# DLRM top tower: embedding lookups, pairwise dot products, three-layer MLP

A Trainium2 kernel in raw Bass, and a series of changes to it. Each change is traced through the code, then its result is given.

The batch is processed in blocks of 512 samples, four 128-sample tiles each, by hand-synchronised engines. GPSIMD gathers most embedding rows. The `PICKED` tables are instead looked up one block ahead by one-hot matmuls: SP loads `raw` and `ids_row`, ACT and DVE split the table into `tbl_hi` and `tbl_lo`, DVE builds one-hots in a ring of four, and the tensor engine accumulates in `ps_l`. Per tile the tensor engine transposes rows, which DVE and ACT copy into `xt`, and forms Gram products in `ps_g`, which they move into `feat`. Three layers follow; with N1 = 4 and N2 = 2 a block has RESULTS = 7 results, even ones in `ps_m` and odd ones in `ps_g[1]`, each read by ACT, which posts `m_free`. Counting semaphores, several with initial credits, order everything.

## The inputs

The reference program's inputs, by name, type and shape:

~~~text
r_dense_features: float32 [2048, 128]
ids: int32 [2048, 26]
tbl_0: float32 [1250, 128]
tbl_1: float32 [125000, 128]
tbl_2: float32 [1000, 128]
tbl_3: float32 [1000, 128]
tbl_4: float32 [12500, 128]
tbl_5: float32 [1000, 128]
tbl_6: float32 [12500, 128]
tbl_7: float32 [1000, 128]
tbl_8: float32 [1250, 128]
tbl_9: float32 [1000, 128]
tbl_10: float32 [1250, 128]
tbl_11: float32 [1250, 128]
tbl_12: float32 [1250, 128]
tbl_13: float32 [1000, 128]
tbl_14: float32 [1250, 128]
tbl_15: float32 [1250, 128]
tbl_16: float32 [1250, 128]
tbl_17: float32 [1000, 128]
tbl_18: float32 [1000, 128]
tbl_19: float32 [1000, 128]
tbl_20: float32 [12500, 128]
tbl_21: float32 [1000, 128]
tbl_22: float32 [1000, 128]
tbl_23: float32 [1250, 128]
tbl_24: float32 [1250, 128]
tbl_25: float32 [12500, 128]
W_top1: float32 [607, 512]
b_top1: float32 [512]
W_top2: float32 [512, 256]
b_top2: float32 [256]
W_top3: float32 [256, 1]
~~~

## The kernel

This version passes the check below.

~~~python
from contextlib import ExitStack
import concourse.bass as bass
from concourse import mybir
P = 128
Q = 32
F32 = mybir.dt.float32
F32R = mybir.dt.float32r
I32 = mybir.dt.int32
ACT = mybir.ActivationFunctionType
ALU = mybir.AluOpType
PICKED = (2, 3, 17, 18)
def runs(fields):
    out = []
    for at, f in enumerate(fields):
        if out and out[-1][1] + out[-1][2] == f:
            out[-1][2] += 1
        else:
            out.append([at, f, 1])
    return out
def part(n, places, i):
    return range(n * i // places, n * (i + 1) // places)
def dlrm_tower(nc, dense, ids, ids_t, tables, w_top1, b_top1, w_top2, b_top2, w_top3, out):
    B, D = dense.shape
    F = len(tables)
    NF = F + 1
    H1, H2 = w_top1.shape[1], w_top2.shape[1]
    U = 4
    BS = U * P
    BLOCKS = B // BS
    NG = 4
    NCOL = 28
    CH = NCOL // 4
    UG = 8
    UNITS = P // (NG * UG)
    N1, N2 = H1 // P, H2 // P
    RESULTS = N1 + N2 + 1
    turned = [f for f in range(NF) if f not in PICKED]
    TG = 4
    TGROUPS = -(-len(turned) // TG)
    NT = TGROUPS // 2
    NP = len(PICKED)
    V = tables[PICKED[0]].shape[0]
    VC = 8
    VP = V // VC
    RING = 4
    LOOKS = NP * VC
    TILE_LOOKS = 4
    HELD = 2
    LAYER_LOOKS = LOOKS - U * TILE_LOOKS
    L1_PLACES = 3
    LAYER_PLACES = 1 + N1 * L1_PLACES + 1 + N1 + 1
    assert all(tables[f].shape[0] == V for f in PICKED) and V == VC * VP and VP <= P and VC % RING == 0
    assert D == P and F < NCOL <= Q and B == BLOCKS * BS and TGROUPS == 6 and BLOCKS > 1
    with ExitStack() as ctx:
        def sb(name, shape, dt=F32):
            return ctx.enter_context(nc.sbuf_tensor(name, shape, dt))
        def psum(name, shape):
            return ctx.enter_context(nc.psum_tensor(name, shape, F32))
        def sem(name):
            return ctx.enter_context(nc.semaphore(name))
        ident = sb("ident", [P, P])
        ids_sb = sb("ids_sb", [P, B // P, F], I32)
        ids_now = sb("ids_now", [P, U, F], I32)
        rows = sb("rows", [P, U, len(turned), D])
        xt = sb("xt", [P, P, Q])
        looked = sb("looked", [P, 2, NP, BS])
        raw = sb("raw", [VP, 2, VC, D])
        tbl_hi = sb("tbl_hi", [VP, 2, VC, D], F32R)
        tbl_lo = sb("tbl_lo", [VP, 2, VC, D], F32R)
        ids_row = sb("ids_row", [P, 2, BS], I32)
        onehot = sb("onehot", [VP, RING, BS], F32R)
        row_no = sb("row_no", [P, VC])
        feat = sb("feat", [P, CH, P])
        feat_hi = sb("feat_hi", [P, CH, BS], F32R)
        feat_lo = sb("feat_lo", [P, CH, BS], F32R)
        x_hi = sb("x_hi", [P, BS], F32R)
        x_lo = sb("x_lo", [P, BS], F32R)
        w1_hi = sb("w1_hi", [P, CH, H1], F32R)
        w1_lo = sb("w1_lo", [P, CH, H1], F32R)
        w1x_hi = sb("w1x_hi", [P, H1], F32R)
        w1x_lo = sb("w1x_lo", [P, H1], F32R)
        w2 = sb("w2", [P, N1, H2])
        w3 = sb("w3", [P, N2])
        b1 = sb("b1", [P, N1])
        b2 = sb("b2", [P, N2])
        h1 = sb("h1", [P, N1, BS])
        h2 = sb("h2", [P, N2, BS])
        y = sb("y", [1, BS])
        late = U - 2
        assert 2 * len(turned) * D >= (CH + 2) * H1
        w1_raw = rows[:, late:U].rearrange("p u f d -> p (u f d)")[:, 0:(CH + 2) * H1]\
            .rearrange("p (c n) -> p c n", n=H1)
        ps_t = [psum(f"ps_t{i}", [P, TG * P]) for i in range(2)]
        ps_g = [psum(f"ps_g{i}", [P, UG, P]) for i in range(2)]
        ps_m, ps_l = psum("ps_m", [P, BS]), psum("ps_l", [P, BS])
        ident_zero, ident_ready = sem("ident_zero"), sem("ident_ready")
        row_no_ready = sem("row_no_ready")
        pads_ready = sem("pads_ready")
        w1_zero, w1_loaded, wx_loaded = sem("w1_zero"), sem("w1_loaded"), sem("wx_loaded")
        wx_summed, w1_hi_ready, w1_lo_ready = sem("wx_summed"), sem("w1_hi_ready"), sem("w1_lo_ready")
        wr_loaded = sem("wr_loaded")
        ids_loaded, ids_copied = sem("ids_loaded"), sem("ids_copied")
        tiles_begun = sem("tiles_begun")
        dense_loaded = [sem(f"dense_loaded{u}") for u in range(U)]
        gathered = [sem(f"gathered{u}") for u in range(U)]
        slot_free = sem("slot_free")
        raw_loaded = [sem(f"raw_loaded{i}") for i in range(2)]
        hi_ready, lo_ready = sem("hi_ready"), sem("lo_ready")
        onehot_ready = sem("onehot_ready")
        onehot_begun = sem("onehot_begun")
        l_ready, l_free = sem("l_ready"), sem("l_free")
        m_ready, m_free = sem("m_ready"), sem("m_free")
        filled = sem("filled")
        t_ready = [sem(f"t_ready{i}") for i in range(2)]
        t_free = [sem(f"t_free{i}") for i in range(2)]
        g_ready = sem("g_ready")
        g_free = [sem(f"g_free{i}") for i in range(2)]
        f_hi_ready, f_lo_ready = sem("f_hi_ready"), sem("f_lo_ready")
        y_stored = sem("y_stored")
        block = ctx.enter_context(nc.Block())
        def pair_row(a, b):
            return D + F + a * (F - 1) - a * (a - 1) // 2 + b - a - 1
        def before(k):
            return 2 if k >= 2 else k + NP - max(x for x in range(NP) if x % 2 == k % 2)
        def turns_done(s, u, k=TGROUPS):
            return NT * (U * s + u) + k // 2 + 1
        def turn_bank(k):
            return ps_g[0][:, TG * (k % 2):TG * (k % 2) + TG, :].rearrange("p i d -> p (i d)") if k // 2 == 1 \
                else ps_t[k % 2]
        def tile_looks(u, v):
            return [u * TILE_LOOKS + x for x in part(TILE_LOOKS, UNITS, v)]
        def result_bank(k):
            return ps_g[1][:, 0:BS // P, :].rearrange("p i b -> p (i b)") if k % 2 else ps_m[:, :]
        def layer_looks(i):
            return [U * TILE_LOOKS + x for x in part(LAYER_LOOKS, LAYER_PLACES, i)]
        @block.gpsimd
        def _(pool):
            pool.wait_ge(ident_zero, 1)
            nc.gpsimd.affine_select(out=ident[:, :], in_=ident[:, :], compare_op=ALU.not_equal, fill=1.0,
                                    base=0, pattern=[[-1, P]], channel_multiplier=1).then_inc(ident_ready, 1)
            nc.gpsimd.iota(row_no[:, :], pattern=[[1, VC]], base=0, channel_multiplier=VC,
                           allow_small_or_imprecise_dtypes=True).then_inc(row_no_ready, 1)
            pool.wait_ge(ids_loaded, 16)
            with pool.Fori(0, BLOCKS) as s:
                for u in range(U):
                    pool.wait_ge(slot_free, U * s + u + 1)
                    nc.gpsimd.tensor_copy(ids_now[:, u, :], ids_sb[:, U * s + u, :]).then_inc(ids_copied, 1)
                    pool.wait_ge(ids_copied, U * s + u + 1)
                    pool.sem_inc(tiles_begun, 1)
                    for at, f in enumerate(turned[:-1]):
                        pool.indirect_dma_start(
                            rows[:, u, at, :], None, tables[f],
                            bass.IndirectOffsetOnAxis(ids_now[:, u, f:f + 1], 0)).then_inc(gathered[u], 16)
        @block.sync
        def _(sp):
            def load_lookup(blk, k, first=False):
                b, f = k % 2, PICKED[k]
                if not (first and k < 2):
                    sp.wait_ge(onehot_ready, VC * (NP * blk + k - before(k) + 1))
                src = tables[f].rearrange("(p c) d -> p c d", c=VC)
                most = VP // 16 * 16
                sp.dma_start(raw[0:most, b], src[0:most]).then_inc(raw_loaded[b], 16)
                sp.dma_start(raw[most:VP, b], src[most:VP]).then_inc(raw_loaded[b], 16)
                sp.dma_start(ids_row[:, b, :], ids_t[f:f + 1, bass.ds(blk * BS, BS)].broadcast_to([P, BS]))\
                    .then_inc(raw_loaded[b], 16)
            sp.dma_start(ids_sb[:, :, :], ids.rearrange("(t p) f -> p t f", p=P)).then_inc(ids_loaded, 16)
            for k in range(2):
                load_lookup(0, k, first=True)
            sp.dma_start(w1_raw[:, CH, :], w_top1[0:D, :]).then_inc(wx_loaded, 16)
            sp.dma_start(w1_raw[:, CH + 1, :], w_top1[w_top1.shape[0] - D:, :]).then_inc(wx_loaded, 16)
            sp.wait_ge(w1_zero, 1)
            for a in range(F - 1):
                if a == F // 2:
                    load_lookup(0, 2, first=True)
                c, j = a // 4, a % 4
                sp.dma_start(w1_raw[Q * j + a + 1:Q * j + F, c, :],
                              w_top1[pair_row(a, a + 1):pair_row(a, F - 1) + 1, :]).then_inc(w1_loaded, 16)
            for j in range(4):
                n = len(range(j, F, 4))
                sp.dma_start(w1_raw[Q * j + F:Q * j + F + 1, 0:n, :],
                              w_top1[D + j:D + F:4, :].unsqueeze(0)).then_inc(w1_loaded, 16)
            for k in range(3, NP):
                load_lookup(0, k, first=True)
            with sp.Fori(0, BLOCKS - 1) as s:
                for k in range(NP):
                    load_lookup(s + 1, k)
            sp.wait_ge(y_stored, 16 * (BLOCKS + 1))
        def move_transposed(eng, copy, s, u, k):
            eng.wait_ge(t_ready[k % 2], NT * (U * s + u) + k // 2 + 1)
            for at, f, n in runs(turned[TG * k:TG * k + TG]):
                last = copy(xt[:, :, f:f + n],
                            turn_bank(k)[:, at * P:(at + n) * P].rearrange("p (f b) -> p b f", f=n))
            last.then_inc(t_free[k % 2], 1)
        def move_gram(eng, copy, mine, quads, s, u, v):
            eng.wait_ge(g_ready, UNITS * (U * s + u) + v + 1)
            for q in quads:
                for j in range(4):
                    src = ps_g[v % 2][Q * q:Q * q + Q, :, q * NCOL:(q + 1) * NCOL]\
                        .rearrange("p i (c j) -> p j i c", j=4)[:, j]
                    b = v * NG * UG + q
                    dst = feat[Q * j:Q * j + Q, :, b:b + NG * (UG - 1) + 1:NG].rearrange("p c i -> p i c")
                    last = copy(dst, src)
            last.then_inc(g_free[mine], 1)
        @block.vector
        def _(dve):
            def move_looked(blk, k):
                dve.wait_ge(l_ready, NP * blk + k + 1)
                nc.vector.tensor_copy(looked[:, blk % 2, k, :], ps_l[:, :]).then_inc(l_free, 1)
            def make_onehots(blk, chunks):
                for x in chunks:
                    k, c = divmod(x, VC)
                    b = k % 2
                    if c == 0:
                        dve.wait_ge(hi_ready, NP * blk + k + 1)
                        nc.vector.tensor_tensor(tbl_lo[:, b], raw[:, b], tbl_hi[:, b].bitcast(F32),
                                                ALU.subtract).then_inc(lo_ready, 1)
                    dve.wait_ge(onehot_begun, LOOKS * blk + x + 1)
                    nc.vector.tensor_tensor(onehot[:, c % RING, :], ids_row[0:VP, b, :],
                                            row_no[0:VP, c:c + 1].broadcast_to([VP, BS]),
                                            ALU.is_equal).then_inc(onehot_ready, 1)
                    if c == RING - 2 and k > 0:
                        move_looked(blk, k - 1)
            def block_steps(s, look):
                def split_feat(u):
                    dve.wait_ge(f_hi_ready, U * s + u + 1)
                    nc.vector.tensor_tensor(feat_lo[:, :, u * P:(u + 1) * P], feat[:, :, :],
                                            feat_hi[:, :, u * P:(u + 1) * P].bitcast(F32),
                                            ALU.subtract).then_inc(f_lo_ready, 1)
                for u in range(U):
                    for k in range(0, TGROUPS, 2):
                        move_transposed(dve, nc.vector.tensor_copy, s, u, k)
                    dve.wait_ge(t_free[1], turns_done(s, u))
                    bs = slice(u * P, (u + 1) * P)
                    nc.vector.tensor_tensor(x_lo[:, bs], xt[:, :, F], x_hi[:, bs].bitcast(F32), ALU.subtract)
                    for v in range(UNITS):
                        if look:
                            make_onehots(s + 1, tile_looks(u, v))
                        if u > 0 and v == 0:
                            split_feat(u - 1)
                            dve.wait_ge(f_lo_ready, U * s + u)
                        move_gram(dve, nc.vector.tensor_copy, 0, (0, 1), s, u, v)
                if look:
                    make_onehots(s + 1, layer_looks(0))
                split_feat(U - 1)
                if look:
                    for i in range(1, LAYER_PLACES):
                        make_onehots(s + 1, layer_looks(i))
                    move_looked(s + 1, NP - 1)
            nc.vector.memset(ident[:, :], 0.0).then_inc(ident_zero, 1)
            dve.sem_inc(slot_free, late)
            dve.sem_inc(t_free[0], 1)
            dve.sem_inc(g_free[0], 2)
            dve.sem_inc(l_free, 1)
            dve.sem_inc(onehot_begun, RING - 1)
            nc.vector.memset(w1_raw[:, 0:CH, :], 0.0).then_inc(w1_zero, 1)
            nc.vector.memset(xt[:, :, NF:Q], 0.0).then_inc(pads_ready, 1)
            dve.wait_ge(row_no_ready, 1)
            make_onehots(0, range(LOOKS))
            dve.wait_ge(wx_loaded, 32)
            nc.vector.tensor_tensor(w1_raw[:, CH, :], w1_raw[:, CH, :], w1_raw[:, CH + 1, :], ALU.add)\
                .then_inc(wx_summed, 1)
            dve.wait_ge(w1_hi_ready, 2)
            nc.vector.tensor_tensor(w1_lo[:, :, :], w1_raw[:, 0:CH, :], w1_hi[:, :, :].bitcast(F32),
                                    ALU.subtract).then_inc(w1_lo_ready, 1)
            nc.vector.tensor_tensor(w1x_lo[:, :], w1_raw[:, CH, :], w1x_hi[:, :].bitcast(F32), ALU.subtract)\
                .then_inc(w1_lo_ready, 1)
            move_looked(0, NP - 1)
            dve.wait_ge(w1_lo_ready, 2)
            dve.sem_inc(slot_free, U - late)
            dve.wait_ge(wr_loaded, 16 * (N1 + N2 + N2 + 1))
            with dve.Fori(0, BLOCKS - 1) as s:
                block_steps(s, True)
            block_steps(BLOCKS - 1, False)
        @block.scalar
        def _(act):
            def split_table(blk, k, first=False):
                b = k % 2
                act.wait_ge(raw_loaded[b], 48 * (len(range(b, NP, 2)) * blk + k // 2 + 1))
                if not (first and k < 2):
                    act.wait_ge(l_ready, NP * blk + k - before(k) + 1)
                nc.scalar.copy(tbl_hi[:, b], raw[:, b]).then_inc(hi_ready, 1)
            def split_tables(blk, chunks, first=False):
                for x in chunks:
                    if x % VC == VC // 2 and x // VC + 1 < NP:
                        split_table(blk, x // VC + 1, first)
            def load_dense(s, u):
                act.dma_start(rows[:, u, len(turned) - 1, :], dense[bass.ds(s * BS + u * P, P), :])\
                    .then_inc(dense_loaded[u], 16)
            def block_steps(s, look):
                def split_feat(u):
                    for i in range(2):
                        act.wait_ge(g_free[i], UNITS * (U * s + u + 1) + 2)
                    nc.scalar.copy(feat_hi[:, :, u * P:(u + 1) * P], feat[:, :, :]).then_inc(f_hi_ready, 1)
                if look:
                    split_table(s + 1, 0)
                for u in range(U):
                    bs = slice(u * P, (u + 1) * P)
                    for k in (1, 3):
                        move_transposed(act, nc.scalar.copy, s, u, k)
                    act.wait_ge(l_free, NP * (s + 1) + 1)
                    for at, f, n in runs(PICKED):
                        last = nc.scalar.copy(xt[:, :, f:f + n],
                                              looked[:, s % 2, at:at + n, bs].rearrange("p f b -> p b f"))
                    last.then_inc(filled, 1)
                    k = TGROUPS - 1
                    at = len(turned) - 1 - TG * k
                    act.wait_ge(t_ready[k % 2], NT * (U * s + u) + k // 2 + 1)
                    nc.scalar.copy(x_hi[:, bs], turn_bank(k)[:, at * P:(at + 1) * P])
                    move_transposed(act, nc.scalar.copy, s, u, k)
                    if u > 0:
                        split_feat(u - 1)
                    for v in range(UNITS):
                        if look:
                            split_tables(s + 1, tile_looks(u, v))
                        if u > 0 and v == 0:
                            act.wait_ge(f_lo_ready, U * s + u)
                        move_gram(act, nc.scalar.copy, 1, (2, 3), s, u, v)
                    if look:
                        load_dense(s + 1, u)
                split_feat(U - 1)
                outs = [(h1[:, n], b1[:, n:n + 1]) for n in range(N1)] + [(h2[:, n], b2[:, n:n + 1])
                                                                        for n in range(N2)]
                place = 0
                if look:
                    split_tables(s + 1, layer_looks(0))
                    place = 1
                for k, (dst, bias) in enumerate(outs):
                    if look:
                        n = L1_PLACES if k < N1 else N1 // N2
                        if k == N1:
                            n += 1
                        for i in range(n):
                            split_tables(s + 1, layer_looks(place + i))
                        place += n
                    act.wait_ge(m_ready, RESULTS * s + k + 1)
                    nc.scalar.activation(dst, result_bank(k), ACT.Relu, bias=bias).then_inc(m_free, 1)
                if look:
                    split_tables(s + 1, layer_looks(place))
                    assert place + 1 == LAYER_PLACES
                act.wait_ge(m_ready, RESULTS * (s + 1))
                act.wait_ge(y_stored, 16 * (s + 1))
                nc.scalar.copy(y[:, :], result_bank(RESULTS - 1)[0:1, :]).then_inc(m_free, 1)
                act.wait_ge(m_free, RESULTS * (s + 1) + 1)
                act.dma_start(out[bass.ds(s * BS, BS), :].rearrange("b o -> o b"), y[:, :]).then_inc(y_stored, 16)
            act.sem_inc(t_free[1], 1)
            act.sem_inc(g_free[1], 2)
            act.sem_inc(m_free, 1)
            act.sem_inc(y_stored, 16)
            for u in range(late):
                load_dense(0, u)
            split_table(0, 0, first=True)
            split_table(0, 1, first=True)
            act.dma_start(w2[:, :, :], w_top2.rearrange("(k p) n -> p k n", p=P)).then_inc(wr_loaded, 16)
            for k in range(N2):
                act.dma_start(w3[:, k:k + 1], w_top3[k * P:(k + 1) * P, :]).then_inc(wr_loaded, 16)
            for k in range(N1):
                act.dma_start(b1[:, k:k + 1], b_top1[k * P:(k + 1) * P].unsqueeze(1)).then_inc(wr_loaded, 16)
            for k in range(N2):
                act.dma_start(b2[:, k:k + 1], b_top2[k * P:(k + 1) * P].unsqueeze(1)).then_inc(wr_loaded, 16)
            split_tables(0, range(VC, LOOKS), first=True)
            act.wait_ge(w1_loaded, 16 * (F - 1 + 4))
            nc.scalar.copy(w1_hi[:, :, :], w1_raw[:, 0:CH, :]).then_inc(w1_hi_ready, 1)
            act.wait_ge(wx_summed, 1)
            nc.scalar.copy(w1x_hi[:, :], w1_raw[:, CH, :]).then_inc(w1_hi_ready, 1)
            act.wait_ge(w1_lo_ready, 2)
            for u in range(late, U):
                load_dense(0, u)
            act.wait_ge(wr_loaded, 16 * (N1 + N2 + N2 + 1))
            with act.Fori(0, BLOCKS - 1) as s:
                block_steps(s, True)
            block_steps(BLOCKS - 1, False)
        @block.tensor
        def _(pe):
            def look_up(blk, chunks):
                for x in chunks:
                    k, c = divmod(x, VC)
                    b = k % 2
                    if c == 0:
                        pe.wait_ge(l_free, NP * blk + k + 1)
                        pe.wait_ge(lo_ready, NP * blk + k + 1)
                    pe.wait_ge(onehot_ready, LOOKS * blk + x + 1)
                    nc.tensor.matmul(ps_l[:, :], tbl_hi[:, b, c, :], onehot[:, c % RING, :],
                                     start=(c == 0), stop=False).then_inc(onehot_begun, 1)
                    last = nc.tensor.matmul(ps_l[:, :], tbl_lo[:, b, c, :], onehot[:, c % RING, :],
                                            start=False, stop=(c == VC - 1))
                    if c == VC - 1:
                        last.then_inc(l_ready, 1)
            def block_steps(s, look):
                looks_done = 0
                def look_up_to(x):
                    nonlocal looks_done
                    look_up(s + 1, range(looks_done, x))
                    looks_done = max(looks_done, x)
                for u in range(U):
                    pe.wait_ge(dense_loaded[u], 16 * (s + 1))
                    pe.wait_ge(gathered[u], 16 * (len(turned) - 1) * (s + 1))
                    for k in range(TGROUPS):
                        if k == 2:
                            for i in range(2):
                                pe.wait_ge(g_free[i], UNITS * (U * s + u) + 1)
                        elif k // 2 != 1:
                            pe.wait_ge(t_free[k % 2], turns_done(s, u, max(k - 2, 0)))
                        for i in range(min(TG, len(turned) - TG * k)):
                            last = nc.tensor.transpose(turn_bank(k)[:, i * P:(i + 1) * P],
                                                       rows[:, u, TG * k + i, :], ident[:, :])
                        last.then_inc(t_ready[k % 2], 1)
                    if look:
                        look_up_to(u * TILE_LOOKS)
                    for i in range(2):
                        pe.wait_ge(t_free[i], turns_done(s, u))
                    pe.wait_ge(filled, U * s + u + 1)
                    for v in range(UNITS):
                        for i in range(2):
                            pe.wait_ge(g_free[i], UNITS * (U * s + u) + v + 1)
                        for i in range(UG):
                            b = (v * UG + i) * NG
                            last = nc.tensor.matmul(ps_g[v % 2][:, i, 0:NG * NCOL], xt[:, b:b + NG, :],
                                                    xt[:, b:b + NG, 0:NCOL], start=True, stop=True)
                            if v == 0 and i == 0:
                                last.then_inc(slot_free, 1)
                        last.then_inc(g_ready, 1)
                        if look:
                            look_up_to(u * TILE_LOOKS + (TILE_LOOKS - HELD) * (v + 1) // UNITS)
                place = 0
                def layer_place():
                    nonlocal place
                    if look:
                        look_up_to(max([looks_done] + [x + 1 for x in layer_looks(place)]))
                    place += 1
                def results_read(n):
                    pe.wait_ge(m_free, RESULTS * s + n + 1)
                layer_place()
                for n in range(N1):
                    results_read(max(n - 1, 0))
                    ns = slice(n * P, (n + 1) * P)
                    passes = [(w1x_hi[:, ns], x_hi[:, :]), (w1x_lo[:, ns], x_hi[:, :]), (w1x_hi[:, ns], x_lo[:, :])]
                    first_feat = len(passes)
                    for c in range(CH):
                        passes += [(w1_hi[:, c, ns], feat_hi[:, c, :]), (w1_lo[:, c, ns], feat_hi[:, c, :])]
                    first_lo = len(passes)
                    passes += [(w1_hi[:, c, ns], feat_lo[:, c, :]) for c in range(CH)]
                    for i, (w, a) in enumerate(passes):
                        if n == 0 and i == first_feat:
                            pe.wait_ge(f_hi_ready, U * (s + 1))
                        if n == 0 and i == first_lo:
                            pe.wait_ge(f_lo_ready, U * (s + 1))
                        last = nc.tensor.matmul(result_bank(n), w, a, start=(i == 0), stop=(i == len(passes) - 1))
                        if i == len(passes) - 1:
                            last.then_inc(m_ready, 1)
                        if (i + 1) % (len(passes) // L1_PLACES) == 0:
                            layer_place()
                layer_place()
                for n in range(N2):
                    for k in range(N1):
                        if n == 0:
                            results_read(max(k + 1, N1 - 1))
                        last = nc.tensor.matmul(result_bank(N1 + n), w2[:, k, n * P:(n + 1) * P], h1[:, k, :],
                                                start=(k == 0), stop=(k == N1 - 1))
                        if k == N1 - 1:
                            last.then_inc(m_ready, 1)
                        if k % N2 == N2 - 1:
                            layer_place()
                for _ in range(LAYER_PLACES - place):
                    layer_place()
                for k in range(N2):
                    results_read(N1 + k + 1)
                    last = nc.tensor.matmul(result_bank(RESULTS - 1)[0:1, :], w3[:, k:k + 1], h2[:, k, :],
                                            start=(k == 0), stop=(k == N2 - 1))
                last.then_inc(m_ready, 1)
            look_up(0, range(LOOKS))
            pe.wait_ge(ident_ready, 1)
            pe.wait_ge(pads_ready, 1)
            pe.wait_ge(w1_lo_ready, 2)
            pe.wait_ge(wr_loaded, 16 * (N1 + N2 + N2 + 1))
            with pe.Fori(0, BLOCKS - 1) as s:
                block_steps(s, True)
            block_steps(BLOCKS - 1, False)
_TABLES = 26
_INS = (["r_dense_features", "ids"] + [f"tbl_{f}" for f in range(_TABLES)]
        + ["W_top1", "b_top1", "W_top2", "b_top2", "W_top3"])
def kernel(**inputs):
    import numpy as np
    import concourse.bacc as bacc
    from concourse.bass_utils import run_bass_kernel_spmd
    nc = bacc.Bacc("TRN2", target_bir_lowering=False, num_devices=1)
    given = {name: np.ascontiguousarray(inputs[name]) for name in _INS}
    given["ids_t"] = np.ascontiguousarray(given["ids"].T)
    arrays, ap = {}, {}
    for name, a in given.items():
        arrays[f"in_{name}"] = a
        ap[name] = nc.dram_tensor(f"in_{name}", a.shape, mybir.dt.from_np(a.dtype), kind="ExternalInput").ap()
    out = nc.dram_tensor("out_y", (given["ids"].shape[0], 1), F32, kind="ExternalOutput").ap()
    dlrm_tower(nc, ap["r_dense_features"], ap["ids"], ap["ids_t"], [ap[f"tbl_{f}"] for f in range(_TABLES)],
               ap["W_top1"], ap["b_top1"], ap["W_top2"], ap["b_top2"], ap["W_top3"], out)
    r = run_bass_kernel_spmd(nc, [arrays], core_ids=[0])
    return r.results[0]["out_y"]
~~~

## The check

Each version is built for the chip and then run in the instruction-level simulator with its race detector on. The run must end, and the outputs must be finite and agree with the reference within bounds. A version can fail by a data race (a PSUM bank conflict among them), a semaphore race, a deadlock, NaN or inf, wrong values, a read of memory that it has not written, or a refusal by the build. The simulator fills memory that was never written with NaN and refuses most reads of bytes that still belong to an earlier tile.

## Change 1, to the kernel above

~~~diff
--- before.py
+++ after.py
@@ -340,11 +340,11 @@
                 act.wait_ge(m_ready, RESULTS * (s + 1))
                 act.wait_ge(y_stored, 16 * (s + 1))
                 nc.scalar.copy(y[:, :], result_bank(RESULTS - 1)[0:1, :]).then_inc(m_free, 1)
-                act.wait_ge(m_free, RESULTS * (s + 1) + 1)
+                act.wait_ge(m_free, RESULTS * (s + 1) + 2)
                 act.dma_start(out[bass.ds(s * BS, BS), :].rearrange("b o -> o b"), y[:, :]).then_inc(y_stored, 16)
             act.sem_inc(t_free[1], 1)
             act.sem_inc(g_free[1], 2)
-            act.sem_inc(m_free, 1)
+            act.sem_inc(m_free, 2)
             act.sem_inc(y_stored, 16)
             for u in range(late):
                 load_dense(0, u)
@@ -428,10 +428,10 @@
                         look_up_to(max([looks_done] + [x + 1 for x in layer_looks(place)]))
                     place += 1
                 def results_read(n):
-                    pe.wait_ge(m_free, RESULTS * s + n + 1)
+                    pe.wait_ge(m_free, RESULTS * s + n + 2)
                 layer_place()
                 for n in range(N1):
-                    results_read(max(n - 1, 0))
+                    results_read(n - 1)
                     ns = slice(n * P, (n + 1) * P)
                     passes = [(w1x_hi[:, ns], x_hi[:, :]), (w1x_lo[:, ns], x_hi[:, :]), (w1x_hi[:, ns], x_lo[:, :])]
                     first_feat = len(passes)
~~~

The change starts `m_free` at two instead of one, raises the waits on it by one, and lets the first layer's first result wait with `results_read(n - 1)` instead of a clamped zero. Two things are to be checked: whether the previous block's last result has been copied out of `ps_m` before that first matmul overwrites it, and whether every other `m_free` wait still counts the same reads.

`m_free` now holds two credits plus one per read. For n = 0, `results_read(-1)` awaits 7s + 1, which stands for 7s - 1 reads and leaves out the previous block's copy into `y`. Another path orders that copy. After issuing it, ACT waits on `act.wait_ge(m_free, RESULTS * (s + 1) + 2)`, two credits plus every read through the copy, and only then enters the next block. There it fills `xt` and posts `filled`. The tensor engine runs `pe.wait_ge(filled, U * s + u + 1)` in all four tiles before its first layer, so `ps_m` has been read. Block 0 has no earlier result.

Everywhere else credit and constant rise together: `results_read(n)` awaits 7s + n + 2, which two credits turn into 7s + n reads. In the first layer n = 1, 2, 3 ask for 0, 1 and 2 reads of the block, the values that `max(n - 1, 0)` gave. The second layer asks for three, then four, and the third for five and six. The wait before `dma_start` stands for 7(s + 1) reads, the copy included.

Verdict: it passes the check.

Result: the version passed the check.

## Change 2, to the kernel above

~~~diff
--- before.py
+++ after.py
@@ -8,7 +8,7 @@
 I32 = mybir.dt.int32
 ACT = mybir.ActivationFunctionType
 ALU = mybir.AluOpType
-PICKED = (2, 3, 17, 18)
+PICKED = (2, 3, 17, 18, 19)
 def runs(fields):
     out = []
     for at, f in enumerate(fields):
~~~

The change adds field 19 to `PICKED`, so five tables, an odd number, are looked up by one-hot matmuls and one field fewer is gathered and transposed. Two things are to be checked: whether `raw`, `ids_row`, `tbl_hi` and `tbl_lo` are refilled across blocks only after their last reader under `before(k)`, and whether the eight extra looks in `layer_looks` let all engines progress through the `onehot` ring.

With NP = 5, lookups 0, 2, 4 use slot 0 and lookups 1, 3 use slot 1. `before(0)` is 1, `before(1)` is 3 and the rest give 2, so each names the slot's previous user. `load_lookup` awaits all eight one-hots of that user; for k = 0 the count is 40·blk. DVE reads `raw` for `tbl_lo` before those one-hots, after ACT's `hi_ready`, and the one-hots are what read `ids_row`. `split_table` awaits that user's `l_ready`, posted by its last matmul, and `tbl_lo` is rewritten only after `hi_ready`. `raw_loaded` counts three and two loads per block.

LAYER_LOOKS is 24, and place 0 holds look 16. One-hot x needs look x - 3 begun. Look 16 awaits `move_looked(1)`, which follows one-hot 18; one-hots 16 to 18 need looks 13 to 15, issued before look 16. The `split_feat(U - 1)` between them needs only Gram moves. Looks 24 and 32 likewise await one-hots 26 and 34, which need looks 23 and 31. Tables 3 and 4 are split at looks 20 and 28, needing looks 15 and 23.

Verdict: it passes the check.

Result: the version passed the check.

## Change 3, on top of change 1

~~~diff
--- before.py
+++ after.py
@@ -340,7 +340,7 @@
                 act.wait_ge(m_ready, RESULTS * (s + 1))
                 act.wait_ge(y_stored, 16 * (s + 1))
                 nc.scalar.copy(y[:, :], result_bank(RESULTS - 1)[0:1, :]).then_inc(m_free, 1)
-                act.wait_ge(m_free, RESULTS * (s + 1) + 2)
+                act.wait_ge(m_free, RESULTS * (s + 1) + 1)
                 act.dma_start(out[bass.ds(s * BS, BS), :].rearrange("b o -> o b"), y[:, :]).then_inc(y_stored, 16)
             act.sem_inc(t_free[1], 1)
             act.sem_inc(g_free[1], 2)
@@ -453,7 +453,7 @@
                 for n in range(N2):
                     for k in range(N1):
                         if n == 0:
-                            results_read(max(k + 1, N1 - 1))
+                            results_read(k + 1)
                         last = nc.tensor.matmul(result_bank(N1 + n), w2[:, k, n * P:(n + 1) * P], h1[:, k, :],
                                                 start=(k == 0), stop=(k == N1 - 1))
                         if k == N1 - 1:
~~~

The change lowers the `m_free` wait before the output DMA by one and lets the second layer's first result wait with `results_read(k + 1)`, without the floor of `N1 - 1`. Two things are to be checked: whether the copy into `y` has finished before `dma_start` reads it, and whether the third first-layer result has left `ps_m` before the second layer writes that bank.

In the version it starts from `m_free` begins at two. When ACT reaches the output of block s, the credits, 7s earlier reads and six relus make 7s + 8, exactly the lowered `RESULTS * (s + 1) + 1`. The copy into `y` is therefore not counted. The Trainium skill, "PSUM — Partial Sum Buffer", says a sequencer waits only for dispatch of earlier engine instructions, so `dma_start` may read `y` too early. This fault sits at the end of the block.

An earlier one is met first. Result 2 lies in `ps_m`, and the third relu reads it into `h1[:, 2]`. Result 4 goes to `ps_m` again. At k = 0, `results_read(1)` awaits 7s + 3, one read; the strongest earlier wait, `results_read(2)` before result 3, covers results 0 and 1 only. The looks between wait on DVE's semaphores, and the last ACT work behind those is the table 3 split, issued before the second relu. Nothing orders the third relu's read before the second layer's first matmul writes the same bank and quadrants.

Verdict: it fails with a data race.

Result: the version failed with a data race.

~~~text
PsumBankConflict: PSUM bank conflict (core 0): PE WRITE(ps_m) and the earlier Activation READ(ps_m) both use PSUM bank 6, partitions 0-31, and nothing orders them: the earlier instruction is Activation instruction #190 and engine PE is only synchronized with Activation instructions through #189. Two engines may not access one 2048-byte PSUM bank within the same 32-partition quadrant at the same time, reads included and whether or not their bytes overlap (here partitions 0-127 on Activation and 0-127 on PE): the bank is one single-ported RAM per partition and the hardware does not arbitrate. On trn2 the NEFF runs to completion and NRT reports TRAINIUM_NC_ERROR_TYPE_PSUM_COLLISION (NRT_EXEC_COMPLETED_WITH_ERR, code 1004), a colliding read can return corrupted data and a colliding Activation or DVE write is mostly dropped; measured for every pairing of a PE write, an Activation read or write and a DVE read or write in one block, clean across quadrants and across banks. Order the two with a semaphore wait, or put them on different banks. (neuron-cc's scheduler fences such pairs, in a pass concourse does not run; Tile serializes the accesses to each PSUM bank.)
[cut]
~~~

## Change 4, on top of change 2

~~~diff
--- before.py
+++ after.py
@@ -44,7 +44,7 @@
     VP = V // VC
     RING = 4
     LOOKS = NP * VC
-    TILE_LOOKS = 4
+    TILE_LOOKS = 5
     HELD = 2
     LAYER_LOOKS = LOOKS - U * TILE_LOOKS
     L1_PLACES = 3
~~~

The change raises `TILE_LOOKS` from four to five, so each tile takes five looks of the next block and the layers take twenty. Two things are to be checked: whether the `onehot` ring has room when `make_onehots` builds two chunks in a tile's last unit while `HELD` keeps two looks back, and whether `move_looked` and `split_table` reach their `l_ready` counts at their new positions.

Unit v of tile u builds one-hot 5u + v, and unit 3 builds both 5u + 3 and 5u + 4. The tensor engine has run looks below 5u + 1, 5u + 2 and 5u + 3 after units 1, 2 and 3. `onehot_begun` starts at three, so one-hot x needs look x - 3 begun; the unit 3 pair needs looks 5u and 5u + 1, run after units 1 and 2. Unit 2's matmuls need only unit 0 moved. The two held looks run after the next tile's transposes, before units 1 and 2 need them.

`move_looked(k - 1)` follows one-hot 8k + 2, and look 8k awaits it. Look 8 is held into tile 2; one-hot 10 is its unit 0 and needs look 7, run in tile 1. Look 16 follows unit 2 of tile 3; one-hot 18 opens unit 3 and needs look 15, run after unit 1. Look 16 then releases one-hot 19. One-hots 26 and 34 need looks 23 and 31. Tables 2, 3, 4 are split at looks 12, 20, 28 and await looks 7, 15, 23, in tiles 1 and 3 and place 3.

Verdict: it passes the check.

Result: the version passed the check.

## Change 5, to the kernel above

~~~diff
--- before.py
+++ after.py
@@ -344,7 +344,7 @@
                 act.dma_start(out[bass.ds(s * BS, BS), :].rearrange("b o -> o b"), y[:, :]).then_inc(y_stored, 16)
             act.sem_inc(t_free[1], 1)
             act.sem_inc(g_free[1], 2)
-            act.sem_inc(m_free, 1)
+            act.sem_inc(m_free, 2)
             act.sem_inc(y_stored, 16)
             for u in range(late):
                 load_dense(0, u)
~~~

The change gives `m_free` two initial credits instead of one and leaves every wait on it as it was. Two things are to be checked: whether `results_read` still holds each matmul until the earlier result in its bank, or the `h1` or `h2` it reads, is done, and whether the `m_free` wait before the output DMA still covers the copy into `y`.

`results_read(n)` still awaits 7s + n + 1, which two credits turn into 7s + n - 1 reads. Results 0 and 2 both use `ps_m`. Before result 2 the tensor engine calls `results_read(1)`, which in block 0 awaits a count of 2, and `act.sem_inc(m_free, 2)` supplies that with no read done. The looks inside results 0 and 1 wait on DVE and on table 2, which ACT split during the tiles, so they order nothing after the first relu. That relu may be reading `ps_m` into `h1[:, 0]` when result 2's first matmul writes it. The Trainium skill, "PSUM — Partial Sum Buffer", calls two engines on one bank and quadrant at once a collision.

Further on, `results_read(4)` at k = 3 of the second layer covers three reads, so `h1[:, 3]` may be unwritten. The wait before the output DMA, `RESULTS * (s + 1) + 1`, is met by two credits, the 7s earlier reads and six relus of the block, and so does not cover the copy into `y`. Both faults come after result 2 in the block; the bank race is met first.

Verdict: it fails with a data race.

Result: the version failed with a data race.

~~~text
PsumBankConflict: PSUM bank conflict (core 0): PE WRITE(ps_m) and the earlier Activation READ(ps_m) both use PSUM bank 6, partitions 0-31, and nothing orders them: the earlier instruction is Activation instruction #187 and engine PE is only synchronized with Activation instructions through #186. Two engines may not access one 2048-byte PSUM bank within the same 32-partition quadrant at the same time, reads included and whether or not their bytes overlap (here partitions 0-127 on Activation and 0-127 on PE): the bank is one single-ported RAM per partition and the hardware does not arbitrate. On trn2 the NEFF runs to completion and NRT reports TRAINIUM_NC_ERROR_TYPE_PSUM_COLLISION (NRT_EXEC_COMPLETED_WITH_ERR, code 1004), a colliding read can return corrupted data and a colliding Activation or DVE write is mostly dropped; measured for every pairing of a PE write, an Activation read or write and a DVE read or write in one block, clean across quadrants and across banks. Order the two with a semaphore wait, or put them on different banks. (neuron-cc's scheduler fences such pairs, in a pass concourse does not run; Tile serializes the accesses to each PSUM bank.)
[cut]
~~~

## Change 6, on top of change 1

~~~diff
--- before.py
+++ after.py
@@ -344,7 +344,7 @@
                 act.dma_start(out[bass.ds(s * BS, BS), :].rearrange("b o -> o b"), y[:, :]).then_inc(y_stored, 16)
             act.sem_inc(t_free[1], 1)
             act.sem_inc(g_free[1], 2)
-            act.sem_inc(m_free, 2)
+            act.sem_inc(m_free, 1)
             act.sem_inc(y_stored, 16)
             for u in range(late):
                 load_dense(0, u)
@@ -453,7 +453,7 @@
                 for n in range(N2):
                     for k in range(N1):
                         if n == 0:
-                            results_read(max(k + 1, N1 - 1))
+                            results_read(k + 1)
                         last = nc.tensor.matmul(result_bank(N1 + n), w2[:, k, n * P:(n + 1) * P], h1[:, k, :],
                                                 start=(k == 0), stop=(k == N1 - 1))
                         if k == N1 - 1:
~~~

The change gives `m_free` one initial credit instead of two, keeps the raised waits, and drops the floor of `N1 - 1` from the second layer's `results_read`. Two things are to be checked: whether each `results_read` in the second and third layers can be met before the result being accumulated is itself read, and whether the `m_free` count awaited before the output DMA is posted by then.

With one credit and the raised waits, `results_read(n)` awaits 7s + n + 2 and so demands n + 1 reads of the block. In block 0 the first layer gets through: its four results await `m_free` at 1, 2, 3 and 4, that is, zero to three reads. The second layer's first result awaits 3, 4 and 5 for k = 0, 1, 2, which the four relus of results 0 to 3 meet. At k = 3 it awaits 6. `m_free` stands at 5, one credit and four reads.

The fifth read is ACT's relu on result 4, which awaits `m_ready` at 5. `m_ready` stands at 4, because result 4 posts it from `if k == N1 - 1:`, the very matmul that is waiting. The tensor engine waits for ACT and ACT for the tensor engine.

The wait before the output DMA, `RESULTS * (s + 1) + 2`, is a second fault: one credit and all seven reads of block 0 make 8 against 9, and ACT posts no more before it. The block never gets that far.

Verdict: it deadlocks.

Result: the version deadlocked.

~~~text
DeadlockException: Deadlock detected!
simulate(): machine quiescent with 11 timeline(s) still parked — deadlock:
  Core 0: PE waits for ACT, ACT waits for PE.
  The program has branches, so an instruction said to be still to come may never run.
  Core 0: PE is stuck at I-2742 (Matmult, kernel.py:457): m_free (Sem132) is 5 and must be >= 6. ACT I-1693 (Activation, kernel.py:336) adds 1 on each pass of its loop, and ACT is stuck in that loop at I-1714; 13 more instructions would add to it.
  Core 0: ACT is stuck at I-1714 (Activation, kernel.py:336): m_ready (Sem131) is 4 and must be >= 5. PE I-2595 (Matmult, kernel.py:447) adds 1 on each pass of its loop, and PE is stuck in that loop at I-2742; 13 more instructions would add to it.
[cut]
~~~

## Change 7, to the kernel above

~~~diff
--- before.py
+++ after.py
@@ -420,53 +420,63 @@
                                 last.then_inc(slot_free, 1)
                         last.then_inc(g_ready, 1)
                         if look:
-                            look_up_to(u * TILE_LOOKS + (TILE_LOOKS - HELD) * (v + 1) // UNITS)
+                            look_up(s + 1, tile_looks(u, 2 + v))
                 place = 0
+                count = [0, 0]
                 def layer_place():
                     nonlocal place
                     if look:
-                        look_up_to(max([looks_done] + [x + 1 for x in layer_looks(place)]))
+                        look_up(s + 1, layer_looks(place))
                     place += 1
-                def results_read(n):
-                    pe.wait_ge(m_free, RESULTS * s + n + 1)
+                def bank(k):
+                    if look or k % 2 == 0:
+                        pe.wait_ge(m_free, (N1 + N2 + 1) * s + count[0] + 1)
+                        count[0] += 1
+                        return ps_m, m_ready
+                    pe.wait_ge(l_free, NP * BLOCKS + count[1] + 1)
+                    count[1] += 1
+                    return ps_l, l_ready
+                def results_read():
+                    pe.wait_ge(m_free, (N1 + N2 + 1) * s + count[0] + 1)
+                    if not look:
+                        pe.wait_ge(l_free, NP * BLOCKS + count[1] + 1)
                 layer_place()
+                pe.wait_ge(f_hi_ready, U * (s + 1))
                 for n in range(N1):
-                    results_read(max(n - 1, 0))
+                    ps, ready = bank(n)
                     ns = slice(n * P, (n + 1) * P)
                     passes = [(w1x_hi[:, ns], x_hi[:, :]), (w1x_lo[:, ns], x_hi[:, :]), (w1x_hi[:, ns], x_lo[:, :])]
-                    first_feat = len(passes)
                     for c in range(CH):
                         passes += [(w1_hi[:, c, ns], feat_hi[:, c, :]), (w1_lo[:, c, ns], feat_hi[:, c, :])]
                     first_lo = len(passes)
                     passes += [(w1_hi[:, c, ns], feat_lo[:, c, :]) for c in range(CH)]
                     for i, (w, a) in enumerate(passes):
-                        if n == 0 and i == first_feat:
-                            pe.wait_ge(f_hi_ready, U * (s + 1))
                         if n == 0 and i == first_lo:
                             pe.wait_ge(f_lo_ready, U * (s + 1))
-                        last = nc.tensor.matmul(result_bank(n), w, a, start=(i == 0), stop=(i == len(passes) - 1))
+                        last = nc.tensor.matmul(ps[:, :], w, a, start=(i == 0), stop=(i == len(passes) - 1))
                         if i == len(passes) - 1:
-                            last.then_inc(m_ready, 1)
+                            last.then_inc(ready, 1)
                         if (i + 1) % (len(passes) // L1_PLACES) == 0:
                             layer_place()
                 layer_place()
+                results_read()
                 for n in range(N2):
+                    ps, ready = bank(N1 + n)
                     for k in range(N1):
-                        if n == 0:
-                            results_read(max(k + 1, N1 - 1))
-                        last = nc.tensor.matmul(result_bank(N1 + n), w2[:, k, n * P:(n + 1) * P], h1[:, k, :],
+                        last = nc.tensor.matmul(ps[:, :], w2[:, k, n * P:(n + 1) * P], h1[:, k, :],
                                                 start=(k == 0), stop=(k == N1 - 1))
                         if k == N1 - 1:
-                            last.then_inc(m_ready, 1)
+                            last.then_inc(ready, 1)
                         if k % N2 == N2 - 1:
                             layer_place()
                 for _ in range(LAYER_PLACES - place):
                     layer_place()
+                results_read()
+                ps, ready = bank(N1 + N2)
                 for k in range(N2):
-                    results_read(N1 + k + 1)
-                    last = nc.tensor.matmul(result_bank(RESULTS - 1)[0:1, :], w3[:, k:k + 1], h2[:, k, :],
+                    last = nc.tensor.matmul(ps[0:1, :], w3[:, k:k + 1], h2[:, k, :],
                                             start=(k == 0), stop=(k == N2 - 1))
-                last.then_inc(m_ready, 1)
+                last.then_inc(ready, 1)
             look_up(0, range(LOOKS))
             pe.wait_ge(ident_ready, 1)
             pe.wait_ge(pads_ready, 1)
~~~

The change rewrites the tensor engine's block: looks follow `tile_looks(u, 2 + v)` and `layer_looks` directly, and results go to `ps_m`, or in the last block alternately to `ps_m` and `ps_l`. Two things are to be checked: whether the other engines read each result from the bank, and through the semaphores, that `bank` selects, and whether the tensor engine performs every look of the next block exactly once.

In the looped blocks `look` is true, so `bank` returns `ps_m, m_ready` for every result, while ACT reads `result_bank(k)`, which is `ps_g[1]` for odd k. In the last block odd results post `l_ready`, though ACT awaits seven posts of `m_ready`. These mismatches lie in the layers, behind the tiles, and a stall comes sooner.

`part(4, 4, 2 + v)` gives 2, 3, 4, 5 for the four units, so tile 0 calls looks 2 to 5 and passes over 0 and 1, and `look_up_to(u * TILE_LOOKS)` in tile 1 would then run 0 to 3, two of them again. In block 0, after unit 0's matmuls, look 2 awaits `onehot_ready` at 32 + 3 = 35. Startup gave 32; DVE builds one-hot 0 in unit 0 and one-hot 1 in unit 1, making 34. Then DVE's `move_gram` for unit 1 awaits `g_ready` at 2. It stands at 1, since the tensor engine has not reached unit 1's matmuls. One-hot 2 belongs to DVE's unit 2, behind that move. ACT's unit 1 move awaits the same `g_ready`. The circle is closed.

Verdict: it deadlocks.

Result: the version deadlocked.

~~~text
DeadlockException: Deadlock detected!
simulate(): machine quiescent with 25 timeline(s) still parked — deadlock:
  core 0 I-1359: parked on SemWait { wait: SyncWait { sync_type: semaphore, id: 138, ant_name: Some("g_ready"), wait_mode: sem_ge_reg, wait_value: None, wait_reg: Some("Activation_tmp_1356") }, receive_overhead_ns: 8 }
  core 0 I-1360: parked on DeviceAcquire { device: Engine { engine: Activation, component: WAIT_STAGE }, role: OTHER, parts: DeviceParts { mask: 65535, mode: 0 } }
  core 0 I-1361: parked on DeviceAcquire { device: Engine { engine: Activation, component: WAIT_STAGE }, role: OTHER, parts: DeviceParts { mask: 65535, mode: 0 } }
  core 0 I-1362: parked on DeviceAcquire { device: Engine { engine: Activation, component: WAIT_STAGE }, role: OTHER, parts: DeviceParts { mask: 65535, mode: 0 } }
[cut]
~~~

## Change 8, to the kernel above

~~~diff
--- before.py
+++ after.py
@@ -234,9 +234,8 @@
                     nc.vector.tensor_tensor(x_lo[:, bs], xt[:, :, F], x_hi[:, bs].bitcast(F32), ALU.subtract)
                     for v in range(UNITS):
                         if look:
-                            make_onehots(s + 1, tile_looks(u, v))
+                            make_onehots(s + 1, tile_looks(u, 2 + v))
                         if u > 0 and v == 0:
-                            split_feat(u - 1)
                             dve.wait_ge(f_lo_ready, U * s + u)
                         move_gram(dve, nc.vector.tensor_copy, 0, (0, 1), s, u, v)
                 if look:
@@ -246,6 +245,12 @@
                     for i in range(1, LAYER_PLACES):
                         make_onehots(s + 1, layer_looks(i))
                     move_looked(s + 1, NP - 1)
+                else:
+                    for k, (dst, bias) in enumerate([(h1[:, 1], b1[:, 1:2]), (h1[:, 3], b1[:, 3:4]),
+                                                     (h2[:, 1], b2[:, 1:2])]):
+                        dve.wait_ge(l_ready, NP * BLOCKS + k + 1)
+                        nc.vector.tensor_scalar(dst, ps_l[:, :], bias, 0.0, ALU.add, ALU.max)\
+                            .then_inc(l_free, 1)
             nc.vector.memset(ident[:, :], 0.0).then_inc(ident_zero, 1)
             dve.sem_inc(slot_free, late)
             dve.sem_inc(t_free[0], 1)
@@ -255,7 +260,7 @@
             nc.vector.memset(w1_raw[:, 0:CH, :], 0.0).then_inc(w1_zero, 1)
             nc.vector.memset(xt[:, :, NF:Q], 0.0).then_inc(pads_ready, 1)
             dve.wait_ge(row_no_ready, 1)
-            make_onehots(0, range(LOOKS))
+            make_onehots(0, range(LOOKS // 2))
             dve.wait_ge(wx_loaded, 32)
             nc.vector.tensor_tensor(w1_raw[:, CH, :], w1_raw[:, CH, :], w1_raw[:, CH + 1, :], ALU.add)\
                 .then_inc(wx_summed, 1)
~~~

The change shifts the vector engine's tile looks to `tile_looks(u, 2 + v)`, removes the per-tile `split_feat(u - 1)`, halves the startup one-hots, and has the last block read three results from `ps_l`. Two things are to be checked: whether the startup `make_onehots` supplies every chunk that `look_up(0, range(LOOKS))` awaits, and whether `f_lo_ready` still reaches the count awaited in each tile.

`make_onehots(0, range(LOOKS // 2))` builds one-hots 0 to 15, which cover lookups 0 and 1 of four. Inside it `move_looked(k - 1)` runs at c = 2 of each lookup after the first, so only `move_looked(0)` runs, and `l_free` reaches 2: one credit and one move. The tensor engine finishes lookups 0 and 1, leaving `l_ready` at 2. Look 16 opens lookup 2 and awaits `l_free` at 3.

DVE meanwhile passes the weight splits, which need only loads and ACT, and reaches `move_looked(0, NP - 1)`, which awaits `l_ready` at 4. Those posts belong to lookups 2 and 3, behind the tensor engine's wait; the third `l_free` belongs behind DVE's. SP's next load awaits `onehot_ready` at 24 with 16 posted, and GPSIMD awaits slots that DVE has yet to free.

A second circle lies behind the startup. `f_lo_ready` is posted only by `split_feat`, and the remaining call follows all four tiles. In tile 1 of block 0 DVE would await a count of 1 that only DVE itself posts later. The startup stall is met first.

Verdict: it deadlocks.

Result: the version deadlocked.

~~~text
DeadlockException: Deadlock detected!
simulate(): machine quiescent with 6 timeline(s) still parked — deadlock:
  Core 0: PE waits for DVE, DVE waits for PE.
  The program has branches, so an instruction said to be still to come may never run.
  Core 0: PE is stuck at I-1966 (EventSemaphore, just before kernel.py:387): l_free (Sem130) is 2 and must be >= 3. DVE I-543 (TensorCopy, kernel.py:208) would add 1, but DVE is stuck at it; 7 more instructions would add to it.
  Core 0: DVE is stuck at I-543 (TensorCopy, kernel.py:208): l_ready (Sem129) is 2 and must be >= 4. PE I-1989 (Matmult, kernel.py:389) would add 1, but comes 16 instructions after I-1966, where PE is stuck; 5 more instructions would add to it.
[cut]
~~~
